# A change to a kernel

A Trainium2 kernel in raw Bass. Each change is traced through the code before it is run; then its result is given, and at the end why.

## The inputs

From the reference program:

~~~python
kernel_name = 'mk_seq_postln_d2_jaxref_r4_42e2cf'
~~~

The reference program's inputs, by name, type and shape:

~~~text
L0_attn_x: float32 [2, 1024, 512]
L0_attn_wq: float32 [512, 512]
L0_attn_wk: float32 [512, 128]
L0_attn_wv: float32 [512, 128]
L0_attn_wo: float32 [512, 512]
L0_ffn_w_fc: float32 [2048, 512]
L0_ffn_w_proj: float32 [512, 2048]
L1_attn_Wqk: float32 [512, 512]
L1_attn_bqk: float32 [512]
L1_attn_Wv: float32 [512, 512]
L1_attn_bv: float32 [512]
L1_attn_Wu: float32 [512, 512]
L1_attn_bu: float32 [512]
L1_attn_Wo: float32 [512, 512]
L1_attn_bo: float32 [512]
L1_attn_ln_g: float32 [512]
L1_attn_ln_b: float32 [512]
L1_ffn_gate_w: float32 [16, 512]
L1_ffn_w_gate_up: float32 [16, 512, 704]
L1_ffn_w_down: float32 [16, 352, 512]
L1_ffn_shared_gate_up: float32 [512, 1408]
L1_ffn_shared_down: float32 [704, 512]
~~~

## The kernel

This version passes the check below. Parts that the changes do not touch are left out, as marked.

~~~python
from contextlib import ExitStack
import numpy as np
import concourse.bass as bass
from concourse import mybir
P = 128
D = 512
KC = D // P
B, N = 2, 1024
NT = B * N // P
TB = N // P
HQ, HKV, HD = 32, 8, 16
GQ = HQ // HKV
# ... lines 13 to 16 left out
NE, TOPK, FE = 16, 2, 352
# ... lines 18 to 28 left out
F32, F16, BF16 = mybir.dt.float32, mybir.dt.float16, mybir.dt.bfloat16
# ... lines 30 to 36 left out
        for l, fn in stages:
# ... lines 38 to 53 left out
def unrolled(n, stages):
    for s in range(n + max(lag for lag, _ in stages)):
        for lag, fn in stages:
            if 0 <= s - lag < n:
                fn(s - lag)
def after(eng, sem, count):
    if not isinstance(count, int) or count > 0:
        eng.wait_ge(sem, count)
class Phase:
# ... lines 63 to 85 left out
    def sem(self, name):
        self.held.append(self.sem_ctx.enter_context(self.nc.semaphore(f"{self.name}_{name}")))
        return self.held[-1]
# ... lines 89 to 93 left out
    last = None
# ... lines 95 to 103 left out
def turn_rows(pe, out, rows, m):
    for k in range(out.shape[1]):
        last = pe.transpose(out[:, k, :], rows[:, k * P:(k + 1) * P], m.ident)
    return last
class LayerNorm:
# ... lines 109 to 115 left out
        self.s_stats, self.s_mv, self.s_var, self.s_rstd, self.s_used = f.sems(
            f"{name}_stats {name}_mv {name}_var {name}_rstd {name}_used")
# ... lines 118 to 131 left out
    def normalize(self, dve, out, x, t, u):
        dve.wait_ge(self.s_rstd, t + 1)
        dve.tensor_scalar(out, x, self.mv[u][:, 0:1], self.rstd[u][:, :], ALU.subtract, ALU.mult).then_inc(self.s_used, 1)
class AbsmaxQuantizer:
# ... lines 136 to 140 left out
    def apply(self, dve, x, t, u):
        dve.tensor_reduce(self.g[u][:, :], x, AX.X, ALU.max, apply_absolute_value=True).then_inc(self.s_max, 1)
# ... lines 143 to 148 left out
                          ALU.max).then_inc(self.s_clipped, 1)
CHUNK = 2 * D
# ... lines 151 to 156 stand in the diff
        return d["L0_ffn_w_fc"].rearrange("(c n p) k -> c p n k", n=2, p=P)[c]
# ... lines 158 to 162 left out
def project_qkv(nc, m, d, b, QT, KT, V):
    HB = HQ + 2 * HKV
    of = lambda fn: (lambda t: fn(t, t % 2))
    with Phase(nc, f"qkv{b}") as f:
        x2 = [f.sb(f"x2{u}", [P, 2, D], F16) for u in range(2)]
        xT = [f.sb(f"xT{u}", [P, 2, KC, P], F16) for u in range(2)]
# ... lines 169 to 176 left out
        ps_q = [f.ps(f"ps_q{u}", [P, 8, P], F16) for u in range(2)]
        ps_k = f.ps("ps_k", [P, 8, P], F16)
        xh_done, xl_done, xt_done, xt_evac, proj_done, v_done = f.sems(
# ... lines 180 to 182 left out
        tr_done, qevac, kevac, init_done, halves = f.sems("tr_done qevac kevac init_done halves")
# ... lines 184 to 186 left out
        raw_in = [f.sem(f"raw_in{u}") for u in range(4)]
# ... lines 188 to 192 left out
        x_in = [f.sem(f"x_in{n}") for n in range(len(X_LOADS))]
        ident_done, ones_done, half_done, wh_done, wl_done = f.sems("ident_done ones_done half_done wh_done wl_done")
# ... lines 195 to 200 stand in the diff
        early_turned, early_high, early_low = f.sems("early_turned early_high early_low")
# ... lines 202 to 204 left out
        with f.block() as block:
            @block.sync
            def _(sp):
                if b == 0:
                    rows = d["L0_attn_x"].rearrange("b (t p) n -> p (b t) n", p=P)
                    sp.dma_start(m.ident, d["consts"][:, 0:P]).then_inc(ident_in, 16)
                    for n, tiles in enumerate(X_LOADS):
                        sp.dma_start(m.X[:, tiles, :], rows[:, tiles, :]).then_inc(x_in[n], 16)
                        if n == 0:
                            sp.dma_start(m.consts[:, P:TABLES + 32], d["consts"][:, P:TABLES + 32]).then_inc(consts_in, 16)
                for c in range(CHUNKS):
# ... lines 216 to 218 left out
                    if b == 0 and c == 3:
                        rows = d["L0_attn_x"].rearrange("b (t p) n -> p (b t) n", p=P)
                        sp.dma_start(m.X[:, TB:NT, :], rows[:, TB:NT, :]).then_inc(later_in, 16)
# ... lines 222 to 224 left out
            def _(pe):
                def xt(t, u):
                    if t < there:
                        return
                    pe.wait_ge(xl_done, t - there + 1)
                    after(pe, xt_evac, t - there - 1)
                    if t in turn_at:
                        pe.wait_ge(early_low, turn_at[t] + 1)
                    if b == 0 and t == 0:
                        pe.wait_ge(ident_done, 1)
                    transpose_parts(pe, ps_xt[u], x2[u], m).then_inc(xt_done, 1)
                def early_turn(t, u):
                    if t in turn_at:
                        n = turn_at[t]
# ... lines 239 to 244 stand in the diff
                    after(pe, v_done, t)
                    for n, (at, size, out) in enumerate(((0, D, ps_qkv[:, 0:D]), (D, KV, ps_qkv[:, D:D + KV]),
                                                         (D + KV, KV, ps_v[:, 0:KV]))):
                        if b == 0 and t == 0 and n < 2:
                            pe.wait_ge(wl_done, n + 1)
# ... lines 250 to 255 stand in the diff
                    pe.wait_ge(qlo_done, t + 1)
# ... lines 257 to 259 left out
                    for g, out in enumerate((ps_q[0], ps_q[1], ps_k)):
# ... lines 261 to 264 left out
                def sums(t, u):
                    if t == TB - 1:
                        pe.wait_ge(abs_done, CHUNKS)
                        pe.wait_ge(v_done, TB)
                        if b == 0:
                            pe.wait_ge(ones_done, 1)
                        pe.matmul(ps_v[:, 0:CHUNKS], m.ones[:, :], part[:, :], start=True, stop=True).then_inc(sum_done, 1)
# ... lines 272 to 278 stand in the diff
                    for w, at, size, sem in (("wq", 0, D, wq_in), ("wk", D, KV, wkv_in), ("wv", D + KV, KV, wkv_in)):
                        act.dma_start(w_qkv[:, :, at:at + size],
                                      d[f"L0_attn_{w}"].rearrange("(k p) n -> p k n", p=P)).then_inc(sem, 16)
                    act.dma_start(w_o, d["L0_attn_wo"].rearrange("(k p) n -> p k n", p=P)).then_inc(wo_in, 16)
                    act.wait_ge(ident_in, 16)
                    act.activation(m.ident16[:, :], m.ident, ACT.Copy).then_inc(ident_done, 1)
                    act.activation(m.identb[:, :], m.ident, ACT.Copy).then_inc(ident_done, 1)
                def weights(t, u):
                    if b == 0 and t == 0:
                        for cols, sem, count in SPLITS:
                            act.wait_ge(sem, count)
                            act.activation(m.wqkv_h[:, :, cols], w_qkv[:, :, cols], ACT.Copy, scale=WS).then_inc(wh_done, 1)
                    if b == 0 and t == 3:
# ... lines 292 to 294 left out
                        act.activation(m.wo_h[:, :, :], w_o, ACT.Copy, scale=WS).then_inc(wh_done, 1)
                def xhi(t, u):
                    if t < there:
                        return
                    after(act, xt_done, t - there - 1)
                    if t == TB:
                        act.wait_ge(later_in, 16)
                    for n, tiles in enumerate(X_LOADS):
                        if b == 0 and t == tiles.start:
                            act.wait_ge(x_in[n], 16)
                    act.activation(x2[u][:, 0, :], m.X[:, t + b * TB, :], ACT.Copy).then_inc(xh_done, 1)
# ... lines 306 to 312 stand in the diff
                    act.wait_ge(rot_done, t + 1)
                    after(act, tr_done, t - 1)
                    for at in (0, 2 * HD):
                        last = act.activation(stack[u][:, 0:HQ, at:at + HD], rot[u][:, 0:HQ, :], ACT.Copy)
                    last.then_inc(qhi_done, 1)
# ... lines 318 to 324 stand in the diff
                        n = turn_at[t]
                        act.wait_ge(early_turned, n + 1)
                        act.activation(m.fxT[n][:, 0, :, :], early_rows(u), ACT.Copy).then_inc(early_high, 1)
# ... lines 328 to 334 stand in the diff
                    dve.memset(stack[u][:, :, 3 * HD:64], 0.0).then_inc(halves, 1)
# ... lines 336 to 343 stand in the diff
                            dve.wait_ge(wh_done, n + 1)
                            dve.scalar_tensor_tensor(m.wqkv_l[:, :, cols], w_qkv[:, :, cols], WS, m.wqkv_h[:, :, cols],
                                                     ALU.mult, ALU.subtract).then_inc(wl_done, 1)
                    if b == 0 and t == 4:
                        dve.wait_ge(wh_done, 3)
                        dve.scalar_tensor_tensor(m.wo_l[:, :, :], w_o, WS, m.wo_h[:, :, :],
                                                 ALU.mult, ALU.subtract).then_inc(wl_done, 1)
                def xevac(t, u):
                    if t < there:
                        return
                    dve.wait_ge(xt_done, t - there + 1)
                    after(dve, proj_done, t - 1)
                    dve.tensor_copy(rows_of(t)[:, :, :, :], ps_xt[u][:, :, :, :]).then_inc(xt_evac, 1)
# ... lines 357 to 359 left out
                def rope(t, u):
# ... lines 361 to 372 left out
                    for e in range(2):
                        last = dve.tensor_tensor(outs[:, :, :, e], pairs[:, :, :, 1 - e],
                                                 sins[:, :, e][:, None, :].to_broadcast([P, H, HD // 2]), ALU.mult)
                    last.then_inc(rope_done, 1)
                def qlo(t, u):
                    dve.wait_ge(qhi_done, t + 1)
                    dve.tensor_tensor(stack[u][:, 0:HQ, HD:2 * HD], rot[u][:, 0:HQ, :], stack[u][:, 0:HQ, 0:HD],
                                      ALU.subtract).then_inc(qlo_done, 1)
# ... lines 381 to 386 stand in the diff
                        dve.tensor_reduce(total[:, :], ps_v[:, 0:CHUNKS], AX.X, ALU.add).then_inc(tot_done, 1)
# ... lines 388 to 398 left out
                def early_norm(t, u):
                    if t in norm_at:
                        n = norm_at[t]
                        ln_x.normalize(dve, xn[n][:, :], m.X[:, n, :], n, n)
                        dve.wait_ge(ln_x.s_used, n + 1)
                        q_x.apply(dve, xn[n][:, :], n, n)
                def low(t, u):
                    if t in turn_at:
                        n = turn_at[t]
                        dve.wait_ge(early_high, n + 1)
                        dve.tensor_tensor(m.fxT[n][:, 1, :, :], early_rows(u), m.fxT[n][:, 0, :, :],
                                          ALU.subtract).then_inc(early_low, 1)
# ... lines 411 to 413 left out
            def _(pool):
# ... lines 415 to 417 left out
                def xlo(t, u):
                    if t < there:
                        return
                    pool.wait_ge(xh_done, t - there + 1)
                    after(pool, xt_done, t - there - 1)
                    pool.tensor_tensor(x2[u][:, 1, :], m.X[:, t + b * TB, :], x2[u][:, 0, :],
                                       ALU.subtract).then_inc(xl_done, 1)
                def rotate(t, u):
                    after(pool, tr_done, t - 1)
                    pool.wait_ge(rope_done, t + 1)
                    pool.tensor_tensor(rot[u][:, :, :], t1[u][:, :, :], t2[u][:, :, :], ALU.add).then_inc(rot_done, 1)
# ... lines 429 to 435 stand in the diff
                    k = rot[u][:, HQ:HQ + HKV, :]
                    blocks = stack[u][:, HQ:HB, :].rearrange("p (j c) d -> p j c d", c=2)
                    for c in range(2):
                        for at in (0, HD):
                            last = pool.tensor_copy(blocks[:, :, c, at:at + HD], k)
                    last.then_inc(khi_done, 1)
                    pool.wait_ge(khi_done, t + 1)
                    for c in range(2):
                        last = pool.tensor_tensor(blocks[:, :, c, 2 * HD:3 * HD], k, blocks[:, :, c, 0:HD], ALU.subtract)
                    last.then_inc(kst_done, 1)
                def early_root(t, u):
                    for n in early if t == 0 else ():
                        ln_x.root(pool, n, n)
# ... lines 449 to 455 stand in the diff
        n = min(4, qt + 1 - 4 * c) * P
# ... lines 457 to 460 left out
UNITS = [(qt, jg) for qt in range(TB) for jg in range(2)]
# ... lines 462 to 472 left out
    bank = [0.0, 0.0, 0.0]
# ... lines 474 to 478 left out
    last = [max(q for q, (y, _) in enumerate(QUADS) if y == x) for x in range(len(UNITS))]
# ... lines 480 to 567 left out
def attend(nc, m, d, b, QT, KT, V):
# ... lines 569 to 574 left out
    with Phase(nc, f"attn{b}") as f:
# ... lines 576 to 583 left out
        ps_t = f.ps("ps_t", [P, 3, 2, 256], F32)
# ... lines 585 to 783 left out
def ternary_ffn(nc, m, d):
    NB = FF // D
    NK = FF // P
    with Phase(nc, "ffn") as f:
        xn = [f.sb(f"xn{u}", [P, D], F32) for u in range(2)]
        xT = m.fxT
# ... lines 790 to 797 left out
        ps_t = [f.ps(f"ps_t{u}", [P, KC, P], F32) for u in range(2)]
        raw = [f.sb(f"raw{u}", [P, D], F32) for u in range(4)]
        raw_in = [f.sem(f"raw_in{u}") for u in range(4)]
        w1h_done, w1l_done = f.sems("w1h_done w1l_done")
        ln_x = LayerNorm(f, m, "lnx", 1e-6)
        sums = [f.sb(f"sums{u}", [P, NB], F32) for u in range(2)]
        whole = [f.sb(f"whole{u}", [P, 1], F32) for u in range(2)]
        spread = [f.sb(f"spread{u}", [P, 1], F32) for u in range(2)]
        var = [f.sb(f"var{u}", [P, 1], F32) for u in range(2)]
        rstd = [f.sb(f"rstd{u}", [P, 1], F32) for u in range(2)]
        ln_r = LayerNorm(f, m, "lnr", 1e-5)
# ... lines 809 to 813 left out
        turn_done, high_done, low_done = f.sems("turn_done high_done low_done")
        X_TURN, H_TURN = 3, 5
        order = []
# ... lines 817 to 823 stand in the diff
            @block.sync
# ... lines 825 to 832 left out
            def _(pe):
                def fc(*banks):
                    def fn(t):
                        u = t % 2
                        if t >= EARLY:
                            pe.wait_ge(low_done, turn[t, None] + 1)
# ... lines 839 to 845 left out
                    return fn
                def xt(t):
                    if t < EARLY:
                        return
                    n = turn[t, None]
# ... lines 851 to 856 stand in the diff
                        for c in chunks:
                            n = turn[t, c]
                            after(pe, low_done, n - 1)
                            turn_rows(pe, ps_t[n % 2], hn[t % 2][:, c * D:(c + 1) * D], m).then_inc(turn_done, 1)
                    return fn
                def proj(*chunks):
                    def fn(t):
                        u = t % 2
                        if chunks[0] == 0:
                            after(pe, r_done, t - 1)
                        for c in chunks:
                            pe.wait_ge(low_done, turn[t, c] + 1)
                            for part in range(2):
                                for k in range(KC * c, KC * c + KC):
                                    last = pe.matmul(ps_y[u][:, :], hT[u][:, part, k, :], m.wprojT[:, k, :],
                                                     start=(k == 0 and part == 0), stop=(k == NK - 1 and part == 1))
                        if chunks[-1] == KC - 1:
# ... lines 874 to 880 stand in the diff
                    def fn(t):
                        for n in banks:
                            act.wait_ge(fc_done, t * NB + n + 1)
                            act.activation(h[t % 2][:, n, :], ps_fc[n][:, :], ACT.Gelu, scale=m.gamma[:, 0:1],
                                           accum_out=sums[t % 2][:, n:n + 1]).then_inc(gelu_done, 1)
                    return fn
                def square(t):
                    u = t % 2
                    act.wait_ge(back_done, t + 1)
                    if t >= 2:
                        act.wait_ge(turn_done, turn[t - 2, 3] + 1)
                    act.activation(hn[u][:, :], h[u][:, :, :].rearrange("p n k -> p (n k)"), ACT.Square,
                                   bias=back[u][:, :], accum_out=spread[u][:, :]).then_inc(square_done, 1)
                def xhi(t):
                    if t < EARLY:
                        return
                    n = turn[t, None]
# ... lines 898 to 903 stand in the diff
                            n = turn[t, c]
                            act.wait_ge(turn_done, n + 1)
                            after(act, y_done, t - 1)
                            act.activation(hT[t % 2][:, 0, KC * c:KC * c + KC, :], ps_t[n % 2][:, :, :], ACT.Copy).then_inc(high_done, 1)
                    return fn
                def h_norm(t):
# ... lines 910 to 913 left out
                def next_high(t):
                    i, k = divmod(t, KC)
# ... lines 916 to 922 stand in the diff
                    if t >= EARLY:
                        ln_x.statistics(dve, m.X[:, t, :][:, None, :], t - EARLY, t % 2)
                def x_norm(t):
                    u = t % 2
                    if t < EARLY:
                        return
                    if t >= EARLY + 2:
                        dve.wait_ge(turn_done, turn[t - 2, None] + 1)
                    ln_x.normalize(dve, xn[u][:, :], m.X[:, t, :], t - EARLY, u)
                    dve.wait_ge(ln_x.s_used, t - EARLY + 1)
                    q_x.apply(dve, xn[u][:, :], t - EARLY, u)
                def xlo(t):
                    if t < EARLY:
                        return
                    n = turn[t, None]
# ... lines 938 to 943 stand in the diff
                    after(dve, shift_done, t - 1)
                    dve.tensor_reduce(whole[u][:, :], sums[u][:, :], AX.X, ALU.add).then_inc(whole_done, 1)
                    dve.wait_ge(whole_done, t + 1)
                    dve.tensor_scalar(back[u][:, :], whole[u][:, :], -1.0 / FF, None, ALU.mult).then_inc(back_done, 1)
                def h_var(t):
                    u = t % 2
                    dve.wait_ge(square_done, t + 1)
                    dve.tensor_scalar(var[u][:, :], spread[u][:, :], 1.0 / FF, 1e-6, ALU.mult, ALU.add).then_inc(var_done, 1)
# ... lines 952 to 954 left out
                def hlo(*chunks):
                    def fn(t):
                        for c in chunks:
                            n = turn[t, c]
                            dve.wait_ge(high_done, n + 1)
                            s = slice(KC * c, KC * c + KC)
                            dve.tensor_tensor(hT[t % 2][:, 1, s, :], ps_t[n % 2][:, :, :], hT[t % 2][:, 0, s, :],
                                              ALU.subtract).then_inc(low_done, 1)
                    return fn
                def residual(t):
# ... lines 965 to 970 left out
                    ln_r.statistics(dve, r[u][:, None, :], t, u)
                def norm(t):
                    ln_r.normalize(dve, m.X[:, t, :], r[t % 2][:, :], t, t % 2)
                def next_low(t):
                    i, k = divmod(t, KC)
                    dve.wait_ge(w1h_done, t + 1)
# ... lines 977 to 983 stand in the diff
                    u = t % 2
# ... lines 985 to 997 left out
LIN_EXPERTS = 14
class ExpertSplit:
    def __init__(self, f, m, d, ring, first, count, shared):
        self.m, self.d, self.ring, self.first = m, d, ring, first * PIECES
        self.kept, self.count = count * PIECES, (count + shared) * PIECES
# ... lines 1003 to 1019 left out
    def load(self, sp, i):
# ... lines 1021 to 1023 left out
        sem = self.raw_in[i % self.ring]
# ... lines 1025 to 1051 left out
    def high(self, act, i):
        u, turn = i % self.ring, i // self.ring
        _, _, _, rows, width = self.piece(i)
        act.wait_ge(self.raw_in[u], 16 * (turn + 1))
        if i < self.kept:
            after(act, self.stored[u], 16 * turn)
        act.activation(self.part(i, 0), self.raw[u][0:rows, 0:width], ACT.Copy, scale=WS).then_inc(self.hi_done, 1)
    def low(self, dve, i):
        _, _, _, rows, width = self.piece(i)
# ... lines 1061 to 1070 stand in the diff
    for k in range(KC):
        for n, (a, b) in enumerate(((0, 0), (0, 1), (1, 0))):
            pe.matmul(out, xT[:, a, k, :], m.w1[:, i, b, k, :], start=(k == 0 and n == 0), stop=False)
def biased(pe, m, out, i):
    return pe.matmul(out, m.ones_row[:, :], m.bias[:, i, :], start=False, stop=True)
def linear_features(nc, m, d):
    with Phase(nc, "lin") as f:
        xT = [f.sb(f"xT{u}", [P, 2, KC, P], F16) for u in range(2)]
# ... lines 1079 to 1082 left out
        ps_z = [f.ps(f"ps_z{n}", [P, D], F32) for n in range(3)]
# ... lines 1084 to 1087 left out
        b_zero, b_in, bh_done, bl_done, ones_done, zero_done = f.sems("b_zero b_in bh_done bl_done ones_done zero_done")
        xh_done, xl_done, xt_done, z_done, e_done, tanh_done, relu_done, k1_done = f.sems(
# ... lines 1090 to 1095 stand in the diff
            def _(sp):
                sp.wait_ge(b_zero, 1)
# ... lines 1098 to 1100 left out
                split.transfers(sp)
                for i, n in enumerate(("ln_g", "ln_b")):
                    sp.dma_start(m.ln_gb[:, i, :], d[f"L1_attn_{n}"][None, :].to_broadcast([P, D])).then_inc(m.gb_in, 16)
                split.wait_stored(sp)
            @block.tensor
# ... lines 1106 to 1119 stand in the diff
                            biased(pe, m, ps_z[n][:, :], n).then_inc(z_done, 1)
# ... lines 1121 to 1127 stand in the diff
                    pe.wait_ge(k_done, t + 1)
                    pe.wait_ge(v_done, t + 1)
                    for g in range(KC):
                        s = slice(g * P, (g + 1) * P)
                        last = pe.matmul(ps_kv[t // TB][:, g, :], relu[u][:, s], tanh[u][:, 0, s],
                                         start=(t % TB == 0 and g == 0), stop=(t % TB == TB - 1 and g == KC - 1))
# ... lines 1134 to 1138 left out
                    last.then_inc(kt_done, 1)
                unrolled(NT, [(1, xt), (2, z), (3, kv)])
# ... lines 1141 to 1148 stand in the diff
                    after(act, k_done, t - 1)
                    act.wait_ge(z_done, t * 3 + 1)
                    act.activation(e[u][:, :], ps_z[0][:, :], ACT.Exp, scale=1.0 / WS).then_inc(e_done, 1)
                    after(act, u_done, t - 1)
                    after(act, kv_done, t - 1)
                    for n in range(2):
                        act.wait_ge(z_done, t * 3 + 2 + n)
                        act.activation(tanh[u][:, n, :], ps_z[1 + n][:, :], ACT.Tanh, scale=0.5 / WS).then_inc(tanh_done, 1)
                def kt_hi(t):
                    act.wait_ge(kt_done, t + 1)
                    act.activation(m.kT[:, 0, :, t * P:(t + 1) * P], ps_k[:, :, :], ACT.Copy).then_inc(kth_done, 1)
                def kv_hi(t):
# ... lines 1161 to 1164 left out
                    for a in range(4):
                        s = slice(a * DL, (a + 1) * DL)
                        act.activation(m.kv[s, t // TB, 0, :, s], ps_kv[t // TB][s, :, s], ACT.Copy,
                                       scale=KV_SCALE / (2 * WS)).then_inc(kvh_done, 1)
                def biases(t):
                    if t == 0:
# ... lines 1171 to 1177 stand in the diff
                def biases(t):
                    if t == 0:
                        dve.wait_ge(bh_done, 1)
                        dve.scalar_tensor_tensor(m.bias[low_row, :, :], m.U[low_row, NT - 4:NT, :], WS, m.bias[low_row, :, :],
# ... lines 1182 to 1188 stand in the diff
                    dve.wait_ge(e_done, t + 1)
                    after(dve, kt_done, t - 1)
                    dve.tensor_scalar(relu[u][:, :], ps_z[0][:, :], 0.0, 1.0 / WS, ALU.max, ALU.mult).then_inc(relu_done, 1)
# ... lines 1192 to 1195 left out
                    dve.scalar_tensor_tensor(v, v, 1.0, ps_z[1][:, :], ALU.add, ALU.mult).then_inc(v_done, 1)
                    dve.wait_ge(tanh_done, t * 2 + 2)
                    dve.scalar_tensor_tensor(m.U[:, t, :], tanh[u][:, 1, :], 1.0, ps_z[2][:, :], ALU.add, ALU.mult).then_inc(u_done, 1)
                def kt_lo(t):
                    s = slice(t * P, (t + 1) * P)
                    dve.wait_ge(kth_done, t + 1)
                    dve.tensor_tensor(m.kT[:, 1, :, s], ps_k[:, :, :], m.kT[:, 0, :, s], ALU.subtract).then_inc(ktl_done, 1)
                def kv_lo(t):
                    if t % TB < TB - 1:
                        return
                    b = t // TB
                    dve.wait_ge(zero_done, 1)
                    for a in range(4):
                        s = slice(a * DL, (a + 1) * DL)
                        dve.wait_ge(kvh_done, 4 * b + a + 1)
# ... lines 1211 to 1217 stand in the diff
                    if t == 0:
                        pool.memset(m.U[0:LO_ROW + 1, NT - 4:NT, :], 0.0).then_inc(b_zero, 1)
                        pool.memset(m.ones_row[:, :], 1.0).then_inc(ones_done, 1)
                def minus_one(t):
                    u = t % 2
                    pool.wait_ge(k1_done, t + 1)
                    pool.tensor_tensor(relu[u][:, :], e[u][:, :], m.ones[:, 0:1].to_broadcast([P, D]),
                                       ALU.subtract).then_inc(k_done, 1)
                unrolled(NT, [(0, biases), (2, minus_one)])
def linear_output_and_route(nc, m, d):
    with Phase(nc, "out") as f:
# ... lines 1229 to 1235 left out
        ps_q = [f.ps(f"ps_q{u}", [P, KC, P], F32) for u in range(2)]
# ... lines 1237 to 1241 left out
        ln_r = LayerNorm(f, m, "lnr", 1e-5)
        q_done, n1_done, n2_done, w_done, wh_done, wl_done, wt_done, wt_evac, y_done, r_done = f.sems(
            "q_done n1_done n2_done w_done wh_done wl_done wt_done wt_evac y_done r_done")
        gate_in, g_done, gh_done, gl_done, xh_done, xl_done, xt_done, xt_evac, l_done, l_evac = f.sems(
# ... lines 1246 to 1251 left out
        split = ExpertSplit(f, m, d, 4, LIN_EXPERTS, NE - LIN_EXPERTS, 1)
        x2_rows = m.x2_d.rearrange("(t p) n -> t p n", p=P)
        with f.block() as block:
# ... lines 1255 to 1267 left out
            def _(pe):
# ... lines 1269 to 1293 left out
                def xt(t):
                    pe.wait_ge(xl_done, t + 1)
                    after(pe, xt_evac, t)
                    transpose_parts(pe, ps_x, x2[t % 2], m).then_inc(xt_done, 1)
# ... lines 1298 to 1310 left out
            def _(act):
# ... lines 1312 to 1325 left out
                def xhi(t):
# ... lines 1327 to 1378 left out
            def _(pool):
# ... lines 1380 to 1384 left out
                def xlo(t):
# ... lines 1386 to 1401 left out
class SharedHalf:
# ... lines 1403 to 1422 left out
    def turn(self, pe, t):
        pe.wait_ge(self.hl_done, t + 1)
        after(pe, self.ht_evac, t)
        for part in range(2):
            for k, (at, size) in enumerate(FCH):
                last = pe.transpose(self.ps_h[0:size, part, k, :], self.h2[t % 2][:, part, at:at + size], self.m.ident16[:, :])
        last.then_inc(self.ht_done, 1)
# ... lines 1430 to 1442 left out
    def high(self, act, t):
# ... lines 1444 to 1465 left out
    def low(self, pool, t):
# ... lines 1467 to 1540 left out
def dispatch(nc, m):
    NB = 2 * NT
    with Phase(nc, "disp") as f:
        half = SharedHalf(f, m, 1, lambda c, k, n: m.ws_g[:, c, k, n, :], lambda c, k, size: m.ws_d[0:size, c, k, :])
        hot16 = f.sb("hot16", [P, NB, NE], F16)
        earlier = f.sb("earlier", [P, P], F16)
# ... lines 1547 to 1550 left out
        tiles = f.sb("tiles", [P, NE], F32)
# ... lines 1552 to 1572 left out
        before = ps_pre[:, :].rearrange("p (b e) -> p b e", e=NE)
# ... lines 1574 to 1580 left out
        with f.block() as block:
            @block.vector
            def _(dve):
                count = [0]
# ... lines 1585 to 1721 left out
def sparse_experts(nc, m, d):
    with Phase(nc, "sparse") as f:
        xg = m.xg
        xT = [f.sb(f"xT{u}", [P, 2, KC, P], F16) for u in range(2)]
# ... lines 1726 to 1734 left out
        xt_done, xt_evac, gu_done, th_done, a_done, h_done = f.sems("xt_done xt_evac gu_done th_done a_done h_done")
# ... lines 1736 to 1743 left out
        with f.block() as block:
            @block.sync
            def _(sp):
                def weights(s, rows, bufs, sem):
# ... lines 1748 to 1774 left out
            def _(pe):
                def xt(t):
                    u = t % 2
                    pe.wait_ge(x_in[u], 16 * (t // 2 + 1))
                    after(pe, xt_evac, t)
                    for part in range(2):
                        for k in range(KC):
                            last = pe.transpose(ps_x[:, part, k, :], xg[u][:, part * D + k * P:part * D + (k + 1) * P],
                                                m.ident16[:, :])
                    last.then_inc(xt_done, 1)
# ... lines 1785 to 1801 left out
                def tr(t):
# ... lines 1803 to 1822 left out
            def _(act):
# ... lines 1824 to 1828 left out
                def hhi(t):
                    act.wait_ge(ht_done, t + 1)
                    after(act, y_done, t - 1)
                    act.activation(hT[t % 2][:, 0, :, :], ps_h[:, :, :], ACT.Copy).then_inc(hh_done, 1)
# ... lines 1833 to 1842 left out
            def _(dve):
# ... lines 1844 to 1857 left out
                def hlo(t):
                    u = t % 2
                    dve.wait_ge(hh_done, t + 1)
                    dve.tensor_tensor(hT[u][:, 1, :, :], ps_h[:, :, :], hT[u][:, 0, :, :], ALU.subtract).then_inc(hl_done, 1)
# ... lines 1862 to 1930 left out
TABLES = 4 * P + 2 * TB * HD
CONST_COLS = TABLES + 32 + NE + 8 + NE * NE + 2 * NT + NT
def build(nc, d, out):
    m = Memory()
    with ExitStack() as ctx:
        def sb(name, shape, dt):
            return ctx.enter_context(nc.sbuf_tensor(name, shape, dt))
        m.X = sb("X", [P, NT, D], F32)
        m.consts = sb("consts", [P, TABLES + 32], F32)
        m.ident = m.consts[:, 0:P]
        m.masks = m.consts[:, P:4 * P].rearrange("p (a k) -> p a k", a=3)
        m.rope = m.consts[:, 4 * P:4 * P + 2 * TB * HD].rearrange("p (a t d) -> p a t d", a=2, d=HD)
        m.select = m.consts[:, TABLES:TABLES + 32]
# ... lines 1944 to 1946 left out
        m.masks16 = sb("masks16", [P, 3, P], BF16)
# ... lines 1948 to 1953 stand in the diff
        size_g, size_d = 2 * KC * 2 * FE, 2 * 3 * D
        m.ws_g = m.arena[:, 0:size_g].rearrange("p (c k n f) -> p c k n f", c=2, k=KC, n=2)
        m.ws_d = m.arena[:, size_g:size_g + size_d].rearrange("p (c k n) -> p c k n", c=2, k=3)
        with ExitStack() as layer0:
# ... lines 1958 to 1962 left out
            with ExitStack() as attn:
# ... lines 1964 to 1969 left out
                with nc.sbuf_tensor("O", [P, TB, D], F32) as m.O:
                    QT = m.arena[:, :].rearrange("p (h n) -> p h n", n=N)
                    with nc.sbuf_tensor("KT", [P, HKV, N], F16) as KT, \
                            nc.sbuf_tensor("V", [P, TB, HKV, 32], F32) as V:
# ... lines 1974 to 2009 left out
def kernel(**inputs):
# ... lines 2011 to 2022 left out
    d["consts"] = nc.dram_tensor("in_consts_dram", a.shape, _mybir.dt.float32, kind="ExternalInput").ap()
# ... lines 2024 to 2027 left out
~~~

## The check

Each version is built for the chip and then run in the instruction-level simulator with its race detector on. The run must end, and the outputs must be finite and agree with the reference within bounds. A version can fail by a data race, a semaphore race, a deadlock, NaN or inf, wrong values, a read of memory that it has not written, or a refusal by the build. The simulator fills memory that was never written with NaN and refuses most reads of bytes that still belong to an earlier tile.

## Change 1, to the kernel above

~~~diff
--- before.py
+++ after.py
@@ -151,6 +151,7 @@
 CHUNKS = D * FF // (P * CHUNK)
 FIRST_UNIT = 3
 EARLY = 2
+SHARED = 3
 X_LOADS = [slice(0, 2), slice(2, 4), slice(4, TB)]
 def ternary_rows(d, w, c):
     if w == 0:
@@ -195,6 +196,7 @@
         SPLITS = [(slice(0, D), wq_in, 16), (slice(D, D + 2 * KV), wkv_in, 32)]
         there = 1 if b == 1 else 0
         rows_of = lambda t: m.fxT[1] if t == (0 if there else TB) else xT[t % 2]
+        qrest = f.sem("qrest")
         early = range(EARLY if b == 1 else 0)
         xn = [f.sb(f"xn{u}", [P, D], F32) for u in early]
         ln_x, q_x = LayerNorm(f, m, "lnx", 1e-6), AbsmaxQuantizer(f, "qx")
@@ -239,6 +241,9 @@
                         pe.wait_ge(q_x.s_clipped, n + 1)
                         after(pe, xt_evac, t - there - 1)
                         turn_rows(pe, early_rows(u), xn[n], m).then_inc(early_turned, 1)
+                def turn(t, u):
+                    if t != 1 or not there:
+                        xt(t, u)
                 def proj(t, u):
                     after(pe, xt_evac, t - there + 1)
                     after(pe, rope_done, t)
@@ -250,6 +255,8 @@
                         last = products(pe, out, lambda k: rows_of(t)[:, 0, k, :],
                                         lambda k: rows_of(t)[:, 1, k, :], lambda k: m.wqkv_h[:, k, at:at + size],
                                         lambda k: m.wqkv_l[:, k, at:at + size], KC)
+                        if there and t == 0 and n == 0:
+                            xt(1, 1)
                     last.then_inc(proj_done, 1)
                 def tr(t, u):
                     pe.wait_ge(qhi_done, t + 1)
@@ -272,7 +279,7 @@
                 def next_xt(t, u):
                     if b == 0 and t == TB - 2:
                         xt(TB, 0)
-                unrolled(TB, [(1, of(xt)), (0, of(early_turn)), (2, of(proj)), (3, of(sums)), (3, of(tr)), (3, of(next_xt))])
+                unrolled(TB, [(1, of(turn)), (0, of(early_turn)), (2, of(proj)), (3, of(sums)), (3, of(tr)), (3, of(next_xt))])
             @block.scalar
             def _(act):
                 if b == 0:
@@ -306,7 +313,7 @@
                 def vals(t, u):
                     act.wait_ge(proj_done, t + 1)
                     if t == 0:
-                        act.wait_ge(init_done, 3)
+                        act.wait_ge(init_done, 3 - b)
                     act.activation(V[:, t, :, 0:HD], ps_v[:, 0:KV].rearrange(
                         "p (h d) -> p h d", d=HD), ACT.Copy, scale=1.0 / WS).then_inc(v_done, 1)
                 def qhi(t, u):
@@ -318,7 +325,8 @@
                 def evac(t, u):
                     act.wait_ge(tr_done, t + 1)
                     for g in range(2):
-                        last = act.activation(QT[:, 8 * g:8 * g + 8, bass.ds(t * P, P)], ps_q[g][:, :, :], ACT.Copy)
+                        n = SHARED if t == TB - 1 and g == 1 else 8
+                        last = act.activation(QT[:, 8 * g:8 * g + n, bass.ds(t * P, P)], ps_q[g][:, 0:n, :], ACT.Copy)
                     last.then_inc(qevac, 1)
                 def high(t, u):
                     if t in turn_at:
@@ -328,7 +336,7 @@
                 def next_xhi(t, u):
                     if b == 0 and t == TB - 2:
                         xhi(TB, 0)
-                unrolled(TB, [(0, of(xhi)), (0, of(weights)), (0, of(high)), (2, of(vals)), (2, of(qhi)), (2, of(next_xhi)), (3, of(evac))])
+                unrolled(TB, [(0, of(xhi)), (1, of(weights)), (0, of(high)), (2, of(vals)), (2, of(qhi)), (2, of(next_xhi)), (3, of(evac))])
             @block.vector
             def _(dve):
                 for u in range(2):
@@ -336,8 +344,9 @@
                 dve.wait_ge(halves, 2)
                 for u in range(2):
                     dve.memset(stack[u][:, HQ:HB, 3 * HD:3 * HD + 1], -1.0).then_inc(init_done, 1)
-                dve.memset(V[:, :, :, HD + 1:32], 0.0)
-                dve.memset(V[:, :, :, HD:HD + 1], 1.0).then_inc(init_done, 1)
+                if b == 0:
+                    dve.memset(V[:, :, :, HD + 1:32], 0.0)
+                    dve.memset(V[:, :, :, HD:HD + 1], 1.0).then_inc(init_done, 1)
                 def weights(t, u):
                     if b == 0 and t == 0:
                         for n, (cols, sem, count) in enumerate(SPLITS):
@@ -381,6 +390,8 @@
                 def evac(t, u):
                     dve.wait_ge(tr_done, t + 1)
                     dve.tensor_copy(KT[:, :, bass.ds(t * P, P)], ps_k[:, :, :]).then_inc(kevac, 1)
+                    if t == TB - 1:
+                        dve.tensor_copy(QT[:, 8 + SHARED:16, bass.ds(t * P, P)], ps_q[1][:, SHARED:8, :]).then_inc(qrest, 1)
                 def threshold(t, u):
                     if t == TB - 1:
                         dve.wait_ge(sum_done, 1)
@@ -429,7 +440,7 @@
                 def keys(t, u):
                     pool.wait_ge(rot_done, t + 1)
                     if t == 0:
-                        pool.wait_ge(init_done, 3)
+                        pool.wait_ge(init_done, 3 - b)
                         if b == 0:
                             pool.wait_ge(half_done, 1)
                     pool.tensor_tensor(pad[:, :], m.minus_half[:, :], m.minus_half[:, :], ALU.add)
@@ -449,7 +460,7 @@
                 def next_xlo(t, u):
                     if b == 0 and t == TB - 2:
                         xlo(TB, 0)
-                unrolled(TB, [(0, of(xlo)), (2, of(rotate)), (2, of(keys)), (2, of(next_xlo)), (0, of(early_root))])
+                unrolled(TB, [(0, of(xlo)), (2, of(rotate)), (2, of(keys)), (2, of(next_xlo)), (1, of(early_root))])
 def score_pairs(qt, jg):
     chunks = []
     for c in range(1 + qt // 4):
@@ -817,7 +828,7 @@
         for s in range(NT + H_TURN):
             if 0 <= s - H_TURN < NT:
                 order += [(s - H_TURN, c) for c in range(KC)]
-            if EARLY <= s - X_TURN < NT:
+            if EARLY <= s - X_TURN <= NT:
                 order += [(s - X_TURN, None)]
         turn = {e: n for n, e in enumerate(order)}
         with f.block() as block:
@@ -851,6 +862,12 @@
                     pe.wait_ge(q_x.s_clipped, t - EARLY + 1)
                     after(pe, low_done, n - 1)
                     turn_rows(pe, ps_t[n % 2], xn[t % 2], m).then_inc(turn_done, 1)
+                def next_xt(t):
+                    if t == NT - 1:
+                        n = turn[NT, None]
+                        pe.wait_ge(ln_r.s_used, 1)
+                        after(pe, low_done, n - 1)
+                        turn_rows(pe, ps_t[n % 2], m.X[:, 0, :], m).then_inc(turn_done, 1)
                 def ht(*chunks):
                     def fn(t):
                         pe.wait_ge(q_h.s_clipped, t + 1)
@@ -874,7 +891,7 @@
                             last.then_inc(y_done, 1)
                     return fn
                 unrolled(NT, [(4, fc(0, 1)), (H_TURN, ht(0)), (4, fc(2)), (H_TURN, ht(1)), (4, fc(3)), (H_TURN, ht(2)),
-                              (H_TURN, proj(0)), (H_TURN, ht(3)), (H_TURN, proj(1)), (X_TURN, xt), (H_TURN, proj(2, 3))])
+                              (H_TURN, proj(0)), (H_TURN, ht(3)), (H_TURN, proj(1)), (X_TURN, xt), (X_TURN + 1, next_xt), (H_TURN, proj(2, 3))])
             @block.scalar
             def _(act):
                 def gelu(*banks):
@@ -898,6 +915,11 @@
                     act.wait_ge(turn_done, n + 1)
                     after(act, fc_done, (t - 1) * NB)
                     act.activation(xT[t % 2][:, 0, :, :], ps_t[n % 2][:, :, :], ACT.Copy).then_inc(high_done, 1)
+                def next_xhi(t):
+                    if t == NT - 1:
+                        n = turn[NT, None]
+                        act.wait_ge(turn_done, n + 1)
+                        act.activation(m.lxT[:, 0, :, :], ps_t[n % 2][:, :, :], ACT.Copy).then_inc(high_done, 1)
                 def hhi(*chunks):
                     def fn(t):
                         for c in chunks:
@@ -916,7 +938,7 @@
                     act.wait_ge(raw_in[t % 4], 16 * (t // 4 + 1))
                     act.activation(m.w1[:, i, 0, k, :], raw[t % 4][:, :], ACT.Copy, scale=WS).then_inc(w1h_done, 1)
                 unrolled(NT, [(4, gelu(0, 1)), (H_TURN, hhi(0)), (4, gelu(2)), (H_TURN, hhi(1)), (4, gelu(3)), (H_TURN, hhi(2)),
-                              (4, square), (H_TURN, hhi(3)), (X_TURN, xhi), (4, h_norm), (0, next_high)])
+                              (4, square), (H_TURN, hhi(3)), (X_TURN, xhi), (X_TURN + 1, next_xhi), (4, h_norm), (0, next_high)])
             @block.vector
             def _(dve):
                 def x_stats(t):
@@ -938,6 +960,12 @@
                     dve.wait_ge(high_done, n + 1)
                     dve.tensor_tensor(xT[t % 2][:, 1, :, :], ps_t[n % 2][:, :, :], xT[t % 2][:, 0, :, :],
                                       ALU.subtract).then_inc(low_done, 1)
+                def next_xlo(t):
+                    if t == NT - 1:
+                        n = turn[NT, None]
+                        dve.wait_ge(high_done, n + 1)
+                        dve.tensor_tensor(m.lxT[:, 1, :, :], ps_t[n % 2][:, :, :], m.lxT[:, 0, :, :],
+                                          ALU.subtract).then_inc(low_done, 1)
                 def h_mean(t):
                     u = t % 2
                     dve.wait_ge(gelu_done, t * NB + NB)
@@ -977,7 +1005,7 @@
                     dve.scalar_tensor_tensor(m.w1[:, i, 1, k, :], raw[t % 4][:, :], WS, m.w1[:, i, 0, k, :],
                                              ALU.mult, ALU.subtract).then_inc(w1l_done, 1)
                 unrolled(NT, [(H_TURN, h_clip), (6, residual), (0, x_stats), (H_TURN, hlo(0)), (6, norm), (H_TURN, hlo(1)), (4, h_mean),
-                              (H_TURN, hlo(2)), (1, next_low), (4, h_var), (H_TURN, hlo(3)), (1, x_norm), (X_TURN, xlo)])
+                              (H_TURN, hlo(2)), (1, next_low), (4, h_var), (H_TURN, hlo(3)), (1, x_norm), (X_TURN, xlo), (X_TURN + 1, next_xlo)])
             @block.gpsimd
             def _(pool):
                 def h_root(t):
@@ -1061,10 +1089,11 @@
         dve.wait_ge(self.hi_done, i + 1)
         dve.scalar_tensor_tensor(self.part(i, 1), self.raw[i % self.ring][0:rows, 0:width], WS, self.part(i, 0),
                                  ALU.mult, ALU.subtract).then_inc(self.lo_done, 1)
-    def spread(self, fn, eng, tiles):
+    def spread(self, fn, eng, tiles, begin=0):
         def at(t):
-            for i in range(t * self.count // tiles, (t + 1) * self.count // tiles):
-                if t < tiles:
+            n = tiles - begin
+            if begin <= t < tiles:
+                for i in range((t - begin) * self.count // n, (t - begin + 1) * self.count // n):
                     fn(eng, i)
         return at
 def weighed(pe, m, out, i, xT):
@@ -1090,6 +1119,7 @@
             "xh_done xl_done xt_done z_done e_done tanh_done relu_done k1_done")
         k_done, v_done, u_done, kv_done, kt_done, kth_done, ktl_done, kvh_done, kvl_done = f.sems(
             "k_done v_done u_done kv_done kt_done kth_done ktl_done kvh_done kvl_done")
+        rows_of = lambda t: m.lxT if t == 0 else xT[t % 2]
         split = ExpertSplit(f, m, d, 6, 0, LIN_EXPERTS, 0)
         with f.block() as block:
             @block.sync
@@ -1106,14 +1136,15 @@
             def _(pe):
                 def xt(t):
                     u = t % 2
-                    after(pe, xl_done, t - 1)
+                    if t == 0:
+                        return
+                    after(pe, xl_done, t - 2)
                     turn_rows(pe, ps_x[u], m.X[:, t, :], m).then_inc(xt_done, 1)
                 def z(t):
-                    u = t % 2
-                    pe.wait_ge(xl_done, t + 1)
+                    after(pe, xl_done, t)
                     if t == 0:
                         for n in range(3):
-                            weighed(pe, m, ps_z[n][:, :], n, xT[u])
+                            weighed(pe, m, ps_z[n][:, :], n, rows_of(t))
                         pe.wait_ge(ones_done, 1)
                         pe.wait_ge(bl_done, 1)
                         for n in range(3):
@@ -1121,7 +1152,7 @@
                         return
                     for n, sem in enumerate((relu_done, v_done, u_done)):
                         after(pe, sem, t)
-                        weighed(pe, m, ps_z[n][:, :], n, xT[u])
+                        weighed(pe, m, ps_z[n][:, :], n, rows_of(t))
                         biased(pe, m, ps_z[n][:, :], n).then_inc(z_done, 1)
                 def kv(t):
                     u = t % 2
@@ -1141,8 +1172,11 @@
             @block.scalar
             def _(act):
                 def xhi(t):
-                    act.wait_ge(xt_done, t + 1)
-                    after(act, z_done, t * 3 - 3)
+                    if t == 0:
+                        return
+                    act.wait_ge(xt_done, t)
+                    if t > 2:
+                        act.wait_ge(z_done, t * 3 - 3)
                     act.activation(xT[t % 2][:, 0, :, :], ps_x[t % 2][:, :, :], ACT.Copy).then_inc(xh_done, 1)
                 def nonlinear(t):
                     u = t % 2
@@ -1171,7 +1205,7 @@
                         act.wait_ge(b_in, 16 * 8)
                         act.activation(m.bias[:, :, :], brow, ACT.Copy, scale=WS).then_inc(bh_done, 1)
                 unrolled(NT, [(1, xhi), (2, biases), (2, nonlinear), (3, kt_hi), (3, kv_hi),
-                              (2, split.spread(split.high, act, NT))])
+                              (1, split.spread(split.high, act, NT, 1))])
             @block.vector
             def _(dve):
                 dve.memset(m.kv[:, :, :, :, :], 0.0).then_inc(zero_done, 1)
@@ -1182,7 +1216,9 @@
                                                  ALU.mult, ALU.subtract).then_inc(bl_done, 1)
                 def xlo(t):
                     u = t % 2
-                    dve.wait_ge(xh_done, t + 1)
+                    if t == 0:
+                        return
+                    dve.wait_ge(xh_done, t)
                     dve.tensor_tensor(xT[u][:, 1, :, :], ps_x[u][:, :, :], xT[u][:, 0, :, :], ALU.subtract).then_inc(xl_done, 1)
                 def features(t):
                     u = t % 2
@@ -1211,7 +1247,7 @@
                         dve.scalar_tensor_tensor(m.kv[s, b, 1, :, s], ps_kv[b][s, :, s], KV_SCALE / (2 * WS), m.kv[s, b, 0, :, s],
                                                  ALU.mult, ALU.subtract).then_inc(kvl_done, 1)
                 unrolled(NT, [(1, xlo), (2, biases), (2, features), (3, kt_lo), (3, kv_lo),
-                              (2, split.spread(split.low, dve, NT))])
+                              (1, split.spread(split.low, dve, NT, 1))])
             @block.gpsimd
             def _(pool):
                 def biases(t):
@@ -1948,6 +1984,7 @@
         m.minus_half = sb("minus_half", [P, 1], F32)
         m.gamma = sb("gamma", [P, 2], F32)
         m.thr = sb("thr", [P, 2, 2], F32)
+        m.lxT = m.consts[:, P:P + D].bitcast(F16).rearrange("p (a k c) -> p a k c", a=2, k=KC)
         m.piece_in = [ctx.enter_context(nc.semaphore(f"piece_in{u}")) for u in range(2)]
         m.arena = sb("arena", [P, 2 * 4 * KC * D], F16)
         m.w1 = m.arena[:, :].rearrange("p (i a k n) -> p i a k n", i=4, a=2, k=KC)
~~~

### Trace

1. Hunks in order:
   - `SHARED = 3` and semaphore `qrest` are added.
   - PE gets `turn`, and `xt(1, 1)` moves inside `proj(0)` for b=1.
   - The `init_done` targets become `3 - b`, and the V memsets run only for b=0.
   - The last `evac` of `ps_q[1]` is split between ACT and DVE.
   - ACT `weights` and Pool `early_root` move from lag 0 to lag 1.
   - In the FFN, `order` gains `(NT, None)`, and `next_xt`, `next_xhi` and `next_xlo` fill `m.lxT`.
   - `spread` gains `begin`.
   - In `linear_features`, tile 0 is read from `m.lxT`, and the counts of xt, xh and xl shift by one.
   - `m.lxT` is a bitcast view of `m.consts[:, P:P + D]`.

2. `turn` with b=1, there=1. At s=1 `turn(0)` reaches `if t < there: return`. At s=2 `turn(1)` is skipped, and `proj(0)` issues its n=0 products and then `xt(1, 1)`, which needs xl_done 1 and whatever `turn_at` asks. Could `proj(0)` wait on something that needs `xt(1)`? Its waits are `after(pe, xt_evac, 0)`, rope_done 0 and v_done 0, all void. Its rows are `m.fxT[1]`, filled during b=0. `last` inside `xt` cannot replace `proj`'s `last`. At s=3 `xt(2, 0)` wants xl_done 2, and `proj(1)` wants xt_evac 1, which `xevac(1)` supplies. `early_turn(2)` would now precede `xt(1)`, but the contents of `turn_at` are left out. The printed lines show no cycle.

3. `init_done`. For b=0, two stack memsets plus one V memset make 3. For b=1, two make 2, equal to `3 - b` in both `vals` and `keys`. Who supplies V columns 16 to 31 for b=1? `vals` writes only `0:HD`, and V is entered in `build` outside the omitted calls, so the b=0 bytes survive as far as the printed lines show.

4. ACT `weights` at lag 1. For t=0 it runs at s=1 behind `xhi(1)`, whose `xt_done` count is -1 and therefore void. DVE's wait on wh_done is met without PE progress. For t=3 it runs at s=4 behind `xhi(4)`, needing xt_done 3, from PE step 3. DVE's t=4 share waits wh_done 3, and the chain behind it uses earlier tiles. `early_root` at s=1 follows only `xlo(1)`, which needs xh_done 1. These close.

5. The split `evac` at t=7. ACT executes `act.wait_ge(tr_done, t + 1)`, reads `ps_q[0][:, 0:8, :]`, then `ps_q[1][:, 0:3, :]`. DVE executes `dve.wait_ge(tr_done, t + 1)`, copies `ps_k`, then reads `ps_q[1][:, SHARED:8, :]`. QT destinations are heads 8 to 10 and 11 to 15, which are disjoint. 8 + 3 = 11 and 5 source heads match 5 destination heads, so coverage is complete.

6. Is anything placed between the two reads of `ps_q[1]`? The tensor is `[P, 8, P]` F16: 8 × 128 × 2 = 2048 bytes, exactly one bank, over all four quadrants. Both engines are released by tr_done reaching 8. ACT's first instruction moves 1024 elements per partition, as does DVE's `ps_k` copy, so the second reads start at similar times. The DVE copy has no wait on qevac, and ACT has none on `qrest` or kevac. `qrest` is incremented, and no printed line waits for it. The Trainium skill's PSUM page says that ScalarE and VectorE reads of one bank and quadrant at the same time collide, reads against reads included and disjoint columns too, with wrong data returned. Nothing printed orders this pair. Elsewhere, for example, `features` waits e_done before DVE reads `ps_z[0]`, after ACT's read of it.

7. FFN `order`. With NT=16, s=19 yields (14, 0..3) and then (16, None); s=20 yields (15, 0..3). PE at s=19 runs `ht(14)` and then `next_xt(15)`. ACT runs `hhi(14)` and then `next_xhi`, and DVE runs `hlo(14)` and then `next_xlo`, all in that order. With n = turn[16, None], PE waits low_done n-1, ACT turn_done n+1 and DVE high_done n+1, so the bank `ps_t[n % 2]` alternates safely. Later (15, c) entries shift through the same map.

8. Is X[:, 0, :] final at `next_xt`? `ln_r.s_used` at 1 is incremented by `norm(0)`'s write of `m.X[:, 0, :]`. This closes.

9. `m.lxT`: 512 F32 columns become 1024 F16, equal to 2 × 4 × 128. It covers columns 128 to 639: the three masks and half of the first rope table. `m.ident` (0 to 127) and `m.select` (768 to 799) are untouched. Rope's users and the attention masks precede the FFN. Whether a later phase still reads `m.masks` is left out.

10. Linear tile counts. `z(0)` reads lxT with no wait and rests on the FFN block having ended. `xt(1)` and `xt(2)` use fresh ps_x[1] and ps_x[0]; `xt(3)` needs xl_done 1, the drain of tile 1. `xhi(3)` waits xt_done 3 and z_done 6, meaning z(1) is done with xT[1]; `xhi(2)` has no earlier user of xT[0]. At t=15 the counts are xt_done 15, z_done 42 and xl_done 15. These agree.

11. `spread` with begin=1 divides by 15 over t=1..15 at s=2..16. The ranges start at 0 and end at count, contiguously. With begin=0 the arithmetic is the former one. ACT `high(i)` precedes DVE `low(i)` through hi_done, and no new wait enters.

12. The tile shifts, the FFN extra turn and the V reuse hold by count. The one fault in printed lines is step 6: a pair of cross-engine reads of one PSUM bank released by the same semaphore value. It counts as a bank conflict if read pairs are flagged. The omitted mask users are a weaker doubt. The forecast is a conflict report in the qkv phase, with a pass possible if the detector ignores two readers.

Verdict before the run: it fails with a data race (chance of passing: 45 in 100).

### Result

The version failed with a data race.

~~~text
PsumBankConflict: PSUM bank conflict (core 0): Activation READ(qkv0_ps_q1) and the earlier DVE READ(qkv0_ps_q1) both use PSUM bank 6, partitions 0-31, and nothing orders them: the earlier instruction is DVE instruction #71 and engine Activation is only synchronized with DVE instructions through #64.
Prior Instruction I-955 : DVE TensorCopy out=[dt.float16@arena_set+12160:[[16384, 128], [1024, 5], [1, 128]]] in=[dt.float16@qkv0_ps_q1_set+384:[[1024, 128], [1, 640]]]  update:S[qkv0_qrest]++1
Current Instruction I-815 : ACT Activation out=[dt.float16@arena_set+9088:[[16384, 128], [1024, 3], [1, 128]]] in=[dt.float16@qkv0_ps_q1_set:[[1024, 128], [1, 384]], 0, 1, 0] func=ActivationFunctionType.Copy  update:S[qkv0_qevac]++1
~~~

## Trying a fix

Step 6 found this: bank 6 is `ps_q[1]`, I-955 is DVE's five-head copy and I-815 ACT's three-head read, both in qkv0. DVE must wait for `qevac` at `t + 1`, which ACT raises on its last `ps_q[1]` read; the `ps_k` copy stays free.

~~~diff
--- before.py
+++ after.py
@@ -392,4 +392,5 @@
                     dve.tensor_copy(KT[:, :, bass.ds(t * P, P)], ps_k[:, :, :]).then_inc(kevac, 1)
                     if t == TB - 1:
+                        dve.wait_ge(qevac, t + 1)
                         dve.tensor_copy(QT[:, 8 + SHARED:16, bass.ds(t * P, P)], ps_q[1][:, SHARED:8, :]).then_inc(qrest, 1)
                 def threshold(t, u):
~~~

`qevac` reaches 8 only when ACT's last `evac` has read `ps_q[1]`, so DVE's read follows it in both batches. ACT's `evac` itself waits for `tr_done` 8, which DVE already has at that point, so no cycle appears. No count or space changes. The left-out users of `m.masks` behind `m.lxT`, and the left-out `turn_at` and `norm_at` tables, could still hide a second fault. Chance of passing: 85 in 100.

The patched version stopped with an error in the simulator.

~~~text
ValueError: indirect scatter repeats destination indices within one instruction (index: positions) {0: [0, 38, 52, 56, 57, 85, 108], 384: [1, 19, 40], 640: [47, 58, 61, 62, 73, 81, 93, 99], 641: [44, 78, 86, 90]} … with different data: trn2 keeps one unpredictable writer; destination indices must be unique within an indirect DMA
~~~

### A second try, on top of the first

The bank conflict is gone, so the first try was right, and a fault it hid now shows. One scatter sends positions 0, 38, 52 and others all to row 0, and rows 384, 640 and 641 repeat too. Rows that several tokens share mean that the running counts in `dispatch` are wrong. Its `earlier` tile is `[P, P]`, and its left-out fill likely comes from `m.masks`. The change lays `m.lxT` over `m.consts` columns 128 to 639; `m.masks` is 128 to 511, so `next_xhi` and `next_xlo` destroy all three masks, the doubt of step 9. A repair can restore them before `dispatch`. Moving `m.lxT` would need to know which mask is read, and a tile of its own needs unknown space. Reloading after `z(0)`, its last printed reader, needs neither.

~~~diff
--- before.py
+++ after.py
@@ -1122,4 +1122,5 @@
             "k_done v_done u_done kv_done kt_done kth_done ktl_done kvh_done kvl_done")
         rows_of = lambda t: m.lxT if t == 0 else xT[t % 2]
+        tables_in = f.sem("tables_in")
         split = ExpertSplit(f, m, d, 6, 0, LIN_EXPERTS, 0)
         with f.block() as block:
@@ -1133,4 +1134,7 @@
                 for i, n in enumerate(("ln_g", "ln_b")):
                     sp.dma_start(m.ln_gb[:, i, :], d[f"L1_attn_{n}"][None, :].to_broadcast([P, D])).then_inc(m.gb_in, 16)
+                sp.wait_ge(z_done, 3)
+                sp.dma_start(m.consts[:, P:P + D], d["consts"][:, P:P + D]).then_inc(tables_in, 16)
+                sp.wait_ge(tables_in, 16)
                 split.wait_stored(sp)
             @block.tensor
~~~

`z_done` reaches 3 after the last product of `z(0)`, so the reload cannot overwrite rows still being read, and the wait for `tables_in` 16 lands it before the phase ends. The 512 columns come back as first loaded. No engine waits for the reload, so it adds no cycle. Risks are one more semaphore, a left-out reader of these columns before or inside `linear_features`, and a wrong guess about how `earlier` is filled. Chance of passing: 82 in 100.

The patched version passed the check.

The last run passes; the bank conflict was already gone in the run before it. Nothing was run on a chip. Both edits cure. The pass shows that something after the reload needs bytes in columns 128 to 639. It does not show which columns, that `earlier` reads a mask, or that the running counts in `dispatch` were wrong: those were guesses, since the reader stands in left-out lines. "No engine waits for the reload" is false: SP does, at `sp.wait_ge(tables_in, 16)`. The split stays, but its two `ps_q[1]` reads no longer overlap, and a reload is added.

## Why change 1 failed

For the first fault the message and the Trainium skill's PSUM page decide: two engines must not touch one bank and quadrant unordered, reads against reads and disjoint columns included. Before the change ACT alone copied `ps_q`, and the printed DVE `evac` touched only `ps_k`. The PSUM page measured error 1004 and wrong reader data for overlapping ScalarE and VectorE reads, so a chip would be harmed when the two overlap; not run here.

For the second fault the rule is that a view laid over a live table may be written only when no later reader needs the old bytes, or when they are restored first. Ordering alone does not help, since every access can be ordered and the values still wrong. Before the change `m.lxT` did not exist, and the linear phase turned tile 0 into its own `xT[0]`.

The trace in hindsight. Step 6 decided the first fault, with the right pair and cause; its result settles step 12's doubt whether read pairs are flagged. Step 4 is false in "`xt_done` count is -1": weights run for b = 0, there = 0, so `t - there - 1` at t = 1 is 0, still void. Step 9 is false in "half of the first rope table": columns 512 to 639 are 128 = TB × HD, the whole first table. Step 9 also left open whether a later phase still reads the masks, and step 12 calls that "a weaker doubt"; the runs bear out a later reader of the overlaid columns. Step 12's "The one fault in printed lines is step 6" holds only because that reader is left out. The pass of the patched version answers step 2's doubt over `turn_at` and step 3's over the survival of V.

To carry over. When an evacuation of one PSUM tensor is split between ScalarE and VectorE, check that a wait orders the two reads wherever both parts share a bank and quadrant; disjoint columns and read-only access do not excuse them. When a new view is laid over an existing table, find that table's readers in every later phase, and keep or restore the bytes that they need.
